# A change to a kernel

A Trainium2 kernel in raw Bass for eight cores. Each change is traced through the code before it is run; then its result is given, and at the end why.

## The inputs

From the reference program:

~~~python
kernel_name = 'mk_seq_postln_d1_jaxref_1024_e19dae'
def setup_inputs(seed: int = 0):
    np.random.seed(seed)
    _w = jnp.asarray
    def _L0_attn_setup():
        import jax, jax.numpy as jnp
        import numpy as np
        B, T, D, H = (4, 8192, 1024, 16)
        EPS = 1e-05
        key = jax.random.key(seed)
        ks = jax.random.split(key, 10)
        s = 1.0 / np.sqrt(D)
        return {'x': jax.random.normal(ks[0], (B, T, D), jnp.float32), 'Wq': jax.random.normal(ks[1], (D, D), jnp.float32) * s, 'bq': jax.random.normal(ks[2], (D,), jnp.float32) * 0.01, 'Wk': jax.random.normal(ks[3], (D, D), jnp.float32) * s, 'bk': jax.random.normal(ks[4], (D,), jnp.float32) * 0.01, 'Wv': jax.random.normal(ks[5], (D, D), jnp.float32) * s, 'bv': jax.random.normal(ks[6], (D,), jnp.float32) * 0.01, 'Wh': jax.random.normal(ks[7], (D, D), jnp.float32) * s, 'bh': jax.random.normal(ks[8], (D,), jnp.float32) * 0.01, 'gamma': jnp.ones((D,), jnp.float32), 'beta': jnp.zeros((D,), jnp.float32)}
    _L0_attn_in = _L0_attn_setup()
    def _L0_ffn_setup():
        import jax, jax.numpy as jnp
        import numpy as np
        EPS = 1e-05
        def _quantize(W):
            gamma = jnp.mean(jnp.abs(W))
            return jnp.clip(jnp.round(W / (gamma + EPS)), -1.0, 1.0)
        key = jax.random.key(seed)
        k_x, k_w1, k_b1, k_w2, k_b2 = jax.random.split(key, 5)
        n_embd = 1024
        d_ff = 4 * n_embd
        B, S = (4, 4096)
        bound1 = 1.0 / np.sqrt(n_embd)
        bound2 = 1.0 / np.sqrt(d_ff)
        x = jax.random.normal(k_x, (B, S, n_embd), dtype=jnp.float32)
        W1 = jax.random.uniform(k_w1, (d_ff, n_embd), jnp.float32, -bound1, bound1)
        b1 = jax.random.uniform(k_b1, (d_ff,), jnp.float32, -bound1, bound1)
        W2 = jax.random.uniform(k_w2, (n_embd, d_ff), jnp.float32, -bound2, bound2)
        b2 = jax.random.uniform(k_b2, (n_embd,), jnp.float32, -bound2, bound2)
        return {'x': x, 'W1': W1, 'b1': b1, 'W2': W2, 'b2': b2}
    _L0_ffn_in = _L0_ffn_setup()
    _d = {
        "L0_attn_x": _L0_attn_in["x"],
        "L0_attn_Wq": _L0_attn_in["Wq"],
        "L0_attn_bq": _L0_attn_in["bq"],
        "L0_attn_Wk": _L0_attn_in["Wk"],
        "L0_attn_bk": _L0_attn_in["bk"],
        "L0_attn_Wv": _L0_attn_in["Wv"],
        "L0_attn_bv": _L0_attn_in["bv"],
        "L0_attn_Wh": _L0_attn_in["Wh"],
        "L0_attn_bh": _L0_attn_in["bh"],
        "L0_attn_gamma": _L0_attn_in["gamma"],
        "L0_attn_beta": _L0_attn_in["beta"],
        "L0_ffn_W1": _L0_ffn_in["W1"],
        "L0_ffn_b1": _L0_ffn_in["b1"],
        "L0_ffn_W2": _L0_ffn_in["W2"],
        "L0_ffn_b2": _L0_ffn_in["b2"],
    }
    _x0 = _d["L0_attn_x"]
    _d["L0_attn_x"] = jax.random.normal(jax.random.fold_in(jax.random.key(seed), 1), (32, 2048, 1024), dtype=_x0.dtype)
    del _x0
    return _d
~~~

## The kernel

This version passes the check below. Parts that the changes do not touch are left out, as marked.

~~~python
import contextlib
import numpy as np
import concourse.bass as bass
import concourse.mybir as mybir
# ... lines 5 to 10 stand in the diff
P = 128
D = 1024
DC = D // P
H = 16
HD = 64
# ... lines 16 to 21 stand in the diff
BIAS = {"Wq": "bq", "Wk": "bk", "Wv": "bv", "Wh": "bh"}
# ... lines 23 to 31 stand in the diff
    w_d = {}
# ... lines 33 to 70 stand in the diff
        P_SP = es.enter_context(nc.psum_tensor("P_SP", [P, 512], F32))
        P_T0 = es.enter_context(nc.psum_tensor("P_T0", [P, 512], F32))
# ... lines 73 to 86 stand in the diff
        pe_tq, s_thi, t_free = sem("pe_tq"), sem("s_thi"), sem("t_free")
        v_wscaled, v_bcol, v_brow8, v_bhi, v_blo = (sem("v_wscaled"), sem("v_bcol"), sem("v_brow8"),
                                                    sem("v_bhi"), sem("v_blo"))
        v_var, s_std, v_nx = sem("v_var"), sem("s_std"), sem("v_nx")
        pe_k, pe_v, pe_a = sem("pe_k"), sem("pe_v"), sem("pe_a")
        v_sub, s_exp, v_vp, s_ehi, v_elo, s_vhi, v_vlo = (sem("v_sub"), sem("s_exp"), sem("v_vp"),
                                                          sem("s_ehi"), sem("v_elo"), sem("s_vhi"), sem("v_vlo"))
        v_asb, v_gabs = sem("v_asb"), sem("v_gabs")
# ... lines 95 to 119 stand in the diff
        def c_msq(y): return sm[:, 6 + y:7 + y]
        def c_var(y): return sm[:, 8 + y:9 + y]
        def c_rs2(y): return sm[:, 10 + y:11 + y]
        def c_bi2(y): return sm[:, 12 + y:13 + y]
        def c_max(y): return sm[:, 16 + 16 * y:32 + 16 * y]
        def c_sum(y): return sm[:, 48 + 16 * y:64 + 16 * y]
        def c_rcp(y): return sm[:, 80 + 16 * y:96 + 16 * y]
        GT0 = 112
# ... lines 128 to 138 stand in the diff
            return AW[:, base:base + n]
        def heads(ap):
            return ap.rearrange("p (h w) -> p h w", h=H)
        def per_head(col):
            return col.unsqueeze(2).broadcast_to([P, H, HD])
# ... lines 144 to 150 stand in the diff
            sp.dma_start(out=AR[8][0:1, :], in_=w_d["gamma"].unsqueeze(0)).then_inc(d_gamma, 16)
            sp.dma_start(out=AR[5][0:1, :], in_=w_d["beta"].unsqueeze(0)).then_inc(d_beta, 16)
            for wi, wn in enumerate(WNAMES):
                for oc in range(DC):
                    n = wi * DC + oc
                    if n == 0:
                        sp.wait_ge(v_bc, 2)
# ... lines 158 to 168 left out
            sp.wait_ge(v_blo, 5)
            for i in range(NT):
                if i >= 2:
                    sp.wait_ge(v_nx, i - 1)
                sp.dma_start(out=AR[i % 2][:, :], in_=rows(x_d, i)).then_inc(d_x[i % 2], 16)
            for i in range(NT):
                if i < 2:
                    sp.wait_ge(v_nx, NT)
# ... lines 177 to 202 stand in the diff
                    g.wait_ge(v_brow8, wi + 1)
                    if wi >= 1:
                        g.wait_ge(d_rowld, 16 * wi)
                    g.dma_start(out=row_d.rearrange("(a b) -> a b", a=8),
                                in_=AR[0][0:8, 0:128]).then_inc(d_rowst, 16)
                    g.wait_ge(d_rowst, 16 * (wi + 1))
                    if wi >= 1:
                        g.wait_ge(v_blo, wi)
# ... lines 211 to 220 left out
            for t in range(2 * FCN):
                if t == 0:
                    g.wait_ge(t_free, TQ_W)
                else:
                    g.wait_ge(v_gabs, t)
                tile = w1_tile(t) if t < FCN else w2_tile(t - FCN)
                g.dma_start(out=AR[8][:, :], in_=tile).then_inc(d_gw, 16)
# ... lines 228 to 236 stand in the diff
            tq = 0
            def finalize(y, var_done, std_done, n, dst_sc, dst_bi):
                v.tensor_scalar(out=c_mu(y), in0=c_s1(y), scalar1=1.0 / D, scalar2=None, op0=ALU.mult)
                v.drain()
                v.tensor_tensor(out=c_msq(y), in0=c_mu(y), in1=c_mu(y), op=ALU.mult)
                v.drain()
                v.scalar_tensor_tensor(out=c_var(y), in0=c_s2(y), scalar=1.0 / D, in1=c_msq(y),
                                       op0=ALU.mult, op1=ALU.subtract).then_inc(var_done, 1)
                v.wait_ge(std_done, n)
                v.reciprocal(out=dst_sc, in_=c_msq(y))
                v.drain()
                v.scalar_tensor_tensor(out=dst_bi, in0=c_mu(y), scalar=-1.0, in1=dst_sc,
                                       op0=ALU.mult, op1=ALU.mult)
                v.drain()
            def sums(src, tmp, y):
                v.tensor_tensor(out=tmp, in0=src, in1=src, op=ALU.mult)
                v.reduce_sum(out=c_s1(y), in_=src, axis=AX.X)
                v.drain()
                v.reduce_sum(out=c_s2(y), in_=tmp, axis=AX.X)
                v.drain()
# ... lines 257 to 267 left out
            for wi, wn in enumerate(WNAMES):
# ... lines 269 to 271 left out
                for oc in range(DC):
                    wb = AR[8 if oc % 2 == 0 else 3]
# ... lines 274 to 406 left out
            for j in range(NT):
# ... lines 408 to 420 left out
                v.wait_ge(pe_y, j + 1)
                v.tensor_tensor(out=AR[y][:, :], in0=AR[y][:, :], in1=P_V[:, :], op=ALU.add).then_inc(v_r1, 1)
                v.drain()
                sums(AR[y][:, :], AR[4 + y][:, :], y)
                finalize(y, v_var2, s_std2, j + 1, c_rs2(y), c_bi2(y))
                v.tensor_scalar(out=AR[4 + y][:, :], in0=AR[y][:, :], scalar1=c_rs2(y), scalar2=c_bi2(y),
# ... lines 427 to 504 stand in the diff
                a.wait_ge(var_done, n)
                a.activation(out=c_msq(y), in_=c_var(y), func=AF.Sqrt, bias=epsc,
                             scale=1.0).then_inc(std_done, 1)
# ... lines 508 to 519 left out
            def evac_hi(dst):
                nonlocal tq
                a.wait_ge(pe_tq, tq + 1)
                a.copy(out=dst, in_=PT[tq % 2][:, 0:512]).then_inc(s_thi, 1)
                tq += 1
# ... lines 525 to 549 left out
            for j in range(NT):
                y = j % 2
                a.wait_ge(v_qsub, j + 1)
                a.activation(out=AR[6 + y][:, :], in_=AR[6 + y][:, :], func=AF.Exp).then_inc(s_qexp, 1)
                for q in range(2):
                    evac_hi(q16[:, q * 512:(q + 1) * 512])
# ... lines 556 to 587 stand in the diff
                nonlocal tq
                if tq >= 2:
                    pe.wait_ge(t_free, tq - 1)
                for k, src in enumerate(srcs):
                    ins = pe.transpose(out=PT[tq % 2][:, k * 128:(k + 1) * 128], in_=src, identity=id32[:])
                ins.then_inc(pe_tq, 1)
                tq += 1
            def two_quads(t):
                for q in range(2):
                    quad([t[:, (4 * q + k) * 128:(4 * q + k + 1) * 128] for k in range(4)])
# ... lines 598 to 600 left out
            for i, row in enumerate((AR[8], AR[5])):
                if i == 1:
                    pe.wait_ge(v_bc, 1)
                for nh in range(2):
                    ins = pe.matmul(out=P_K[:, nh * 512:(nh + 1) * 512], lhsT=ones32[0:1, 0:128],
                                    rhs=row[0:1, nh * 512:(nh + 1) * 512], start=True, stop=True,
                                    skip_group_check=True)
# ... lines 608 to 622 left out
            def proj(dst, lhs_hi, lhs_lo, wn, done):
                slot, pw = WSLOT[wn], RPART[wn]
                for nh in range(2):
                    out = dst[:, nh * 512:(nh + 1) * 512]
                    first = True
                    for ws, lhs in ((slot, lhs_hi), (slot, lhs_lo), (slot + 1, lhs_hi)):
                        for kc in range(DC):
                            pe.matmul(out=out, lhsT=lhs[:, kc * 128:(kc + 1) * 128],
                                      rhs=wsl(ws, kc, nh * 512, 512), start=first, stop=False,
                                      skip_group_check=True)
# ... lines 633 to 681 left out
            for j in range(NT):
# ... lines 683 to 696 left out
                pe.wait_ge(t_free, TQ_A + 6 * (j + 1))
                pe.wait_ge(v_asb, b + 1)
                for c in range(DC):
                    for lo, ro in ((0, 0), (1024, 0), (0, 1024)):
                        ins = pe.matmul(out=P_V[:, c * 128:(c + 1) * 128],
                                        lhsT=q16[:, lo + c * 128:lo + c * 128 + 128],
                                        rhs=A_sb[:, b * 2048 + ro + c * 128:b * 2048 + ro + c * 128 + 128],
# ... lines 704 to 780 stand in the diff
                sync_program(h)
            @block.gpsimd
            def _(h):
                gpsimd_program(h)
            @block.vector
            def _(h):
                vector_program(h)
            @block.scalar
            def _(h):
                scalar_program(h)
            @block.tensor
            def _(h):
                tensor_program(h)
    return nc
def kernel(L0_attn_x, L0_attn_Wq, L0_attn_bq, L0_attn_Wk, L0_attn_bk,
# ... lines 796 to 798 left out
    NB, T, Dm = x.shape
    ncores = 8
    Bc = NB // ncores
    common = {
# ... lines 803 to 806 left out
        "Wv": np.ascontiguousarray(L0_attn_Wv, dtype=np.float32),
        "bv": np.ascontiguousarray(L0_attn_bv, dtype=np.float32),
        "Wh": np.ascontiguousarray(L0_attn_Wh, dtype=np.float32),
# ... lines 810 to 818 stand in the diff
    nc = build_nc(Bc, T)
    in_maps = [dict(common, x=np.ascontiguousarray(x[c * Bc:(c + 1) * Bc]))
               for c in range(ncores)]
    res = run_bass_kernel_spmd(nc, in_maps, core_ids=list(range(ncores)))
    return np.concatenate([r["out"] for r in res.results], axis=0)
~~~

## The check

Each version is built for the chip and then run in the instruction-level simulator with its race detector on. The run must end, and the outputs must be finite and agree with the reference within bounds. A version can fail by a data race, a semaphore race, a deadlock, NaN or inf, wrong values, a read of memory that it has not written, or a refusal by the build. The simulator fills memory that was never written with NaN and refuses most reads of bytes that still belong to an earlier tile.

## Change 1, to the kernel above

~~~diff
--- before.py
+++ after.py
@@ -5,6 +5,8 @@
 from concourse.bass_utils import run_bass_kernel_spmd
 F32 = mybir.dt.float32
 BF16 = mybir.dt.bfloat16
+F16 = mybir.dt.float16
+F8 = mybir.dt.float8e4
 AF = mybir.ActivationFunctionType
 ALU = mybir.AluOpType
 AX = mybir.AxisListType
@@ -16,6 +18,10 @@
 FF = 4096
 FCN = FF // P
 EPS = 1e-5
+NG = 16
+XS = 256.0
+XFW = 14 * 512
+NR = 2
 WNAMES = ("Wk", "Wv", "Wq", "Wh")
 WSLOT = {"Wk": 0, "Wv": 2, "Wq": 4, "Wh": 6}
 RPART = {"Wq": 0, "Wk": 32, "Wv": 64, "Wh": 96}
@@ -23,9 +29,9 @@
 def build_nc(B, T):
     TPB = T // P
     NT = B * TPB
-    NSUP = NT // 2
+    NSUP = NT // 4
     GPER = 2 * FCN // NT
-    assert T % 256 == 0 and 2 * FCN == GPER * NT
+    assert T % 512 == 0 and 2 * FCN == GPER * NT
     nc = bass.Bass("TRN2", target_bir_lowering=False)
     x_d = nc.dram_tensor("x", [B, T, D], F32, kind="ExternalInput").ap()
     ident_d = nc.dram_tensor("ident", [P, P], F32, kind="ExternalInput").ap()
@@ -33,38 +39,55 @@
     for nm, shp in [("Wq", [D, D]), ("bq", [D]), ("Wk", [D, D]), ("bk", [D]),
                     ("Wv", [D, D]), ("bv", [D]), ("Wh", [D, D]), ("bh", [D]),
                     ("gamma", [D]), ("beta", [D]),
-                    ("W1", [FF, D]), ("b1", [FF]), ("W2", [D, FF]), ("b2", [D])]:
+                    ("W1T", [D, FF]), ("b1", [FF]), ("W2T", [FF, D]), ("b2", [D])]:
         w_d[nm] = nc.dram_tensor(nm, shp, F32, kind="ExternalInput").ap()
     out_d = nc.dram_tensor("out", [B, T, D], F32, kind="ExternalOutput").ap()
     x2_d = nc.dram_tensor("x2scr", [B, T, D], F32, kind="Internal").ap()
     row_d = nc.dram_tensor("rowscr", [D], F32, kind="Internal").ap()
+    xform_d = nc.dram_tensor("xform", [NT // 2, P, XFW], F16, kind="Internal").ap()
     def rows(dram, i):
         b, r = i // TPB, (i % TPB) * P
         return dram[b, r:r + P, :]
     def w1_tile(t):
-        return w_d["W1"][t * P:(t + 1) * P, :]
+        return w_d["W1T"][(t // 4) * P:(t // 4 + 1) * P, (t % 4) * 1024:(t % 4 + 1) * 1024]
     def w2_tile(t):
-        return w_d["W2"][(t // 4) * P:(t // 4 + 1) * P,
-                         (t % 4) * 1024:(t % 4 + 1) * 1024]
+        return w_d["W2T"][t * P:(t + 1) * P, :]
     with contextlib.ExitStack() as es:
-        def sbuf(name, shape, dt):
-            return es.enter_context(nc.sbuf_tensor(name, shape, dt))
+        def place(at, tensors):
+            made = []
+            for name, shape, dt, size in tensors:
+                made.append(nc.alloc_sbuf_tensor_at(name, [P] + shape, dt, offset=at))
+                at += (size + 63) // 64 * 64
+            assert at <= nc.sbuf_usable_end, at
+            return made, at
+        base = (nc.sbuf_base + 63) // 64 * 64
+        (id32, ones32, b1c, sm, st_sc, st_bi, bnst, mv), base = place(base, [
+            ("id32", [P], F32, 512), ("ones32", [P], F32, 512), ("b1c", [FCN], F32, 128),
+            ("sm", [152], F32, 608), ("st_sc", [NT], F32, 4 * NT), ("st_bi", [NT], F32, 4 * NT),
+            ("bnst", [2, 12], F32, 96), ("mv", [2, 8], F32, 64)])
+        (AW, AR0, AR1, AR2, AR3, AR4, AR5, AR6, AR7, AR8, A16, A_sb, biasrows, B16, ones16, cb16), _ = place(
+            base, [("AW", [65536], BF16, 131072)]
+            + [(f"ar{i}", [1024], F32, 4096) for i in range(9)]
+            + [("a16", [4096], BF16, 8192), ("A_sb", [B * 2048], BF16, B * 4096),
+               ("biasrows", [4096], BF16, 8192), ("B16", [4096], BF16, 8192),
+               ("ones16", [256], BF16, 512), ("cb16", [4], BF16, 8)])
+        AR = [AR0, AR1, AR2, AR3, AR4, AR5, AR6, AR7, AR8]
+        (W1F, W2Q, HST, RING, XT, STG, XN0, XN1, RES0, RES1, SNAP, HC, T1B, b2b), _ = place(base, [
+            ("W1F", [7, 4, 2048], F8, 57344), ("W2Q", [FCN, 1024], F8, 32768),
+            ("HST", [NG, 2, 2, 256], BF16, 32768), ("RING", [NR, 2, 2, 256], BF16, NR * 2048),
+            ("XT", [56, 256], F16, 28672), ("STG", [14, 512], F16, 14336),
+            ("XN0", [1024], F32, 4096), ("XN1", [1024], F32, 4096),
+            ("RES0", [1024], F32, 4096), ("RES1", [1024], F32, 4096),
+            ("SNAP", [3, 256], F32, 3072), ("HC", [2, 4, 256], F32, 8192),
+            ("T1B", [512], F32, 2048), ("b2b", [1024], F32, 4096)])
+        XN, RES = (XN0, XN1), (RES0, RES1)
+        qbase = base + 57344 + 32768
+        (QL0, QL1, QL2, QL3, QLT, QA21), _ = place(qbase, [
+            ("QL0", [2048], F32, 8192), ("QL1", [2048], F32, 8192), ("QL2", [2048], F32, 8192),
+            ("QL3", [2048], F32, 8192), ("QLT", [2, 2048], BF16, 8192), ("QA21", [2048], F8, 2048)])
+        QL = (QL0, QL1, QL2, QL3)
         def sem(name):
             return es.enter_context(nc.semaphore(name))
-        AW = sbuf("AW", [P, 65536], BF16)
-        AR = [sbuf(f"ar{i}", [P, 1024], F32) for i in range(9)]
-        A16 = sbuf("a16", [P, 4096], BF16)
-        A_sb = sbuf("A_sb", [P, B * 2048], BF16)
-        biasrows = sbuf("biasrows", [P, 4096], BF16)
-        b1c = sbuf("b1c", [P, FCN], F32)
-        B16 = sbuf("B16", [P, 4096], BF16)
-        id32 = sbuf("id32", [P, P], F32)
-        ones16 = sbuf("ones16", [P, 256], BF16)
-        ones32 = sbuf("ones32", [P, P], F32)
-        cb16 = sbuf("cb16", [1, 4], BF16)
-        sm = sbuf("sm", [P, 152], F32)
-        st_sc = sbuf("st_sc", [P, NT], F32)
-        st_bi = sbuf("st_bi", [P, NT], F32)
         P_K = es.enter_context(nc.psum_tensor("P_K", [P, 1024], F32))
         P_V = es.enter_context(nc.psum_tensor("P_V", [P, 1024], F32))
         P_A = es.enter_context(nc.psum_tensor("P_A", [P, 512], F32))
@@ -73,14 +96,13 @@
         P_T1 = es.enter_context(nc.psum_tensor("P_T1", [P, 512], F32))
         PT = (P_T0, P_T1)
         P_O = (P_K, P_V)
-        GSL = (P_A, P_SP, P_T0, P_T1)
+        X_P, Y_P, Z_P = (P_A, P_SP), P_T0, P_T1
         d_ident, d_gamma, d_beta, d_b1 = sem("d_ident"), sem("d_gamma"), sem("d_beta"), sem("d_b1")
         d_w = (sem("d_w0"), sem("d_w1"))
         d_bias, d_rowst, d_rowld = sem("d_bias"), sem("d_rowst"), sem("d_rowld")
         d_brow = (sem("d_brow0"), sem("d_brow1"))
         d_x = (sem("d_x0"), sem("d_x1"))
         d_gw = sem("d_gw")
-        d_x2ld = (sem("d_x2ld0"), sem("d_x2ld1"), sem("d_x2ld2"), sem("d_x2ld3"))
         d_x2st = (sem("d_x2st0"), sem("d_x2st1"))
         d_out = (sem("d_out0"), sem("d_out1"))
         v_const, pe_bc, v_bc = sem("v_const"), sem("pe_bc"), sem("v_bc")
@@ -95,25 +117,27 @@
         v_nx2, pe_q, pe_h, v_qsub, s_qexp, v_qsm = (sem("v_nx2"), sem("pe_q"), sem("pe_h"), sem("v_qsub"),
                                                     sem("s_qexp"), sem("v_qsm"))
         pe_y, v_r1, v_var2, s_std2, v_x2 = sem("pe_y"), sem("v_r1"), sem("v_var2"), sem("s_std2"), sem("v_x2")
-        pe_gt, v_gs, v_cb, pe_cb = sem("pe_gt"), sem("v_gs"), sem("v_cb"), sem("pe_cb")
-        v_wq = sem("v_wq")
-        pe_g, s_relu, s_hhi, v_hlo, pe_o = sem("pe_g"), sem("s_relu"), sem("s_hhi"), sem("v_hlo"), sem("pe_o")
+        pe_gt, v_q, d_b2 = sem("pe_gt"), sem("v_q"), sem("d_b2")
+        d_q = (sem("d_q0"), sem("d_q1"), sem("d_q2"), sem("d_q3"))
+        d_xn, d_form, d_xt = (sem("d_xn0"), sem("d_xn1")), sem("d_form"), (sem("d_xt0"), sem("d_xt1"))
+        v_comb, s_fhi, v_flo = sem("v_comb"), sem("s_fhi"), sem("v_flo")
+        pe_p1, pe_p2, pe_p6, pe_p5, pe_p7, pe_p3, pe_p4 = (sem("pe_p1"), sem("pe_p2"), sem("pe_p6"), sem("pe_p5"),
+                                                           sem("pe_p7"), sem("pe_p3"), sem("pe_p4"))
+        s_1, s_2, s_3, s_h1, s_h21, s_h22 = (sem("s_1"), sem("s_2"), sem("s_3"), sem("s_h1"), sem("s_h21"),
+                                             sem("s_h22"))
+        v_c11, v_c22, v_c12, v_ring, v_store = sem("v_c11"), sem("v_c22"), sem("v_c12"), sem("v_ring"), sem("v_store")
+        pe_ring, pe_end = sem("pe_ring"), sem("pe_end")
+        d_res, g_b2 = (sem("d_res0"), sem("d_res1")), sem("g_b2")
         v_r2, v_var3, s_std3, v_o = sem("v_r2"), sem("v_var3"), sem("s_std3"), sem("v_o")
         nxT_hi = A16[:, 0:1024]
         nxT_lo = A16[:, 1024:2048]
         xT_hi = A16[:, 2048:3072]
         xT_lo = A16[:, 3072:4096]
-        x2T_hi = A16[:, 0:2048]
-        x2T_lo = A16[:, 2048:4096]
         ek16 = B16[:, 0:2048]
         v16 = B16[:, 2048:4096]
         q16 = B16[:, 0:2048]
         g128 = AR[4][:, :]
         be128 = AR[6][:, :]
-        def hT_hi(r):
-            return B16[:, 2048 + 512 * r:2048 + 512 * r + 256]
-        def hT_lo(r):
-            return B16[:, 2048 + 512 * r + 256:2048 + 512 * r + 512]
         def c_s1(y): return sm[:, 0 + y:1 + y]
         def c_s2(y): return sm[:, 2 + y:3 + y]
         def c_mu(y): return sm[:, 4 + y:5 + y]
@@ -128,11 +152,8 @@
         gacc = (sm[:, GT0:GT0 + 1], sm[:, GT0 + 1:GT0 + 2])
         gtmp2 = sm[:, GT0 + 2:GT0 + 3]
         bcolw = sm[:, 120:128]
-        c_gs = sm[0:1, 145:146]
-        c_c1 = sm[0:1, 146:147]
-        c128 = sm[:, 147:148]
-        negc = sm[:, 148:149]
-        c_d1 = sm[0:1, 150:151]
+        c128 = sm[:, 144:146]
+        negc = sm[:, 146:148]
         epsc = sm[:, 151:152]
         def wsl(slot, kc, lo, n):
             base = slot * 8192 + kc * 1024 + lo
@@ -144,7 +165,17 @@
         TQ_W = 4 * 2 * DC + 3
         TQ_A = TQ_W + 2 * NT
         TQ_B = TQ_A + 6 * NT
-        TQ_Q = TQ_B + 2 * 2 * FCN
+        F_P1, F_P2, F_P3, F_P4, F_P5, F_P6, F_P7 = range(7)
+        FORMS = (F_P5, F_P1, F_P6, F_P7, F_P3, F_P2, F_P4)
+        def tile_of(s, hi, sub):
+            return 4 * s + 2 * sub + hi
+        def quant_load(n):
+            if n < 16:
+                k, i = n // 4, n % 4
+                return w_d["W1T"][(k + 4 * (i // 2)) * P:(k + 4 * (i // 2) + 1) * P,
+                                  (i % 2) * 2048:(i % 2 + 1) * 2048]
+            c = 2 * (n - 16)
+            return w_d["W2T"][c * P:(c + 2) * P, :].rearrange("(c p) d -> p c d", p=P)
         WL = 2 * DC
         def sync_program(sp):
             sp.dma_start(out=id32[:], in_=ident_d).then_inc(d_ident, 16)
@@ -177,26 +208,43 @@
                 else:
                     sp.wait_ge(v_x2, i - 1)
                 sp.dma_start(out=AR[i % 2][:, :], in_=rows(x_d, i)).then_inc(d_x[i % 2], 16)
-            for t in range(2 * FCN):
-                if t < 2:
-                    sp.wait_ge(pe_y, NT)
-                else:
-                    sp.wait_ge(v_wq, t - 1)
-                tile = w1_tile(t) if t < FCN else w2_tile(t - FCN)
-                sp.dma_start(out=AR[8 if t % 2 == 0 else 3][:, :], in_=tile).then_inc(d_w[t % 2], 16)
+            sp.wait_ge(pe_y, NT)
+            sp.wait_ge(v_x2, NT)
+            sp.wait_ge(d_x2st[0], 16 * (NT // 2))
+            sp.wait_ge(d_x2st[1], 16 * (NT // 2))
+            for n in range(32):
+                if n >= 4:
+                    sp.wait_ge(v_q, n - 3)
+                dst = QL[n % 4][:, :] if n < 16 else QL[n % 4][:, :].rearrange("p (c d) -> p c d", c=2)
+                sp.dma_start(out=dst, in_=quant_load(n)).then_inc(d_q[n % 4], 16)
+            sp.wait_ge(v_q, 32)
+            sp.dma_start(out=b2b[:, :], in_=w_d["b2"].unsqueeze(0).broadcast_to([P, D])).then_inc(d_b2, 16)
+            def tokens_in(n):
+                if n >= 1:
+                    sp.wait_ge(v_flo, 7 * n)
+                for u in range(2):
+                    sp.dma_start(out=XN[u][:, :], in_=rows(x2_d, 2 * n + u)).then_inc(d_xn[u], 16)
+            def forms_out(n):
+                sp.wait_ge(v_flo, 7 * (n + 1))
+                sp.dma_start(out=xform_d[n], in_=STG[:, :, :].rearrange("p a b -> p (a b)")).then_inc(d_form, 16)
+            def forms_in(s):
+                for u in range(2):
+                    sp.wait_ge(d_form, 16 * (2 * s + u + 1))
+                    if u == 0 and s >= 1:
+                        sp.wait_ge(pe_p4, NG * s)
+                    sp.dma_start_transpose(out=XT[:, :, u * 128:(u + 1) * 128],
+                                           in_=xform_d[2 * s + u]).then_inc(d_xt[u], 16)
+            for n in range(2):
+                tokens_in(n)
+                forms_out(n)
             for s in range(NSUP):
-                p = s % 2
-                if s == 0:
-                    sp.wait_ge(v_x2, NT)
-                    sp.wait_ge(d_x2st[0], 16 * (NT // 2))
-                    sp.wait_ge(d_x2st[1], 16 * (NT // 2))
-                if s == 1:
-                    sp.wait_ge(v_wq, 2 * FCN)
-                if s >= 2:
-                    sp.wait_ge(v_o, 2 * (s - 1))
-                for u in range(2):
-                    sp.dma_start(out=AR[2 * p + u][:, :],
-                                 in_=rows(x2_d, 2 * s + u)).then_inc(d_x2ld[2 * p + u], 16)
+                if s + 1 < NSUP:
+                    tokens_in(2 * s + 2)
+                forms_in(s)
+                if s + 1 < NSUP:
+                    forms_out(2 * s + 2)
+                    tokens_in(2 * s + 3)
+                    forms_out(2 * s + 3)
         def gpsimd_program(g):
             for wi, wn in enumerate(WNAMES):
                 if wn != "Wh":
@@ -228,9 +276,23 @@
             for j in range(NT):
                 g.wait_ge(v_x2, j + 1)
                 g.dma_start(out=rows(x2_d, j), in_=AR[4 + j % 2][:, :]).then_inc(d_x2st[j % 2], 16)
-            for j in range(NT):
-                g.wait_ge(v_o, j + 1)
-                g.dma_start(out=rows(out_d, j), in_=AR[6 + j % 2][:, :]).then_inc(d_out[j % 2], 16)
+            g.wait_ge(v_q, 32)
+            g.wait_ge(d_b2, 16)
+            for e in range(NT):
+                s, hi, sub = e // 4, (e // 2) % 2, e % 2
+                if e >= 2:
+                    g.wait_ge(d_out[e % 2], 16 * (e // 2))
+                g.dma_start(out=RES[e % 2][:, :], in_=rows(x2_d, tile_of(s, hi, sub))).then_inc(d_res[e % 2], 16)
+                g.wait_ge(d_res[e % 2], 16 * (e // 2 + 1))
+                g.tensor_tensor(out=RES[e % 2][:, :], in0=RES[e % 2][:, :], in1=b2b[:, :],
+                                op=ALU.add).then_inc(g_b2, 1)
+                if e >= 1:
+                    s1, hi1, sub1 = (e - 1) // 4, ((e - 1) // 2) % 2, (e - 1) % 2
+                    g.wait_ge(v_o, e)
+                    g.dma_start(out=rows(out_d, tile_of(s1, hi1, sub1)),
+                                in_=RES[(e - 1) % 2][:, :]).then_inc(d_out[(e - 1) % 2], 16)
+            g.wait_ge(v_o, NT)
+            g.dma_start(out=rows(out_d, NT - 1), in_=RES[(NT - 1) % 2][:, :]).then_inc(d_out[(NT - 1) % 2], 16)
             g.wait_ge(d_out[0], 16 * (NT // 2))
             g.wait_ge(d_out[1], 16 * (NT // 2))
         def vector_program(v):
@@ -427,78 +489,130 @@
                                 op0=ALU.mult, op1=ALU.add).then_inc(v_x2, 1)
             v.wait_ge(d_x2st[0], 16 * (NT // 2))
             v.wait_ge(d_x2st[1], 16 * (NT // 2))
-            for wi in range(2):
-                v.wait_ge(pe_gt, wi + 1)
-                v.reduce_sum(out=c_gs, in_=P_SP[0:1, 128:256], axis=AX.X).then_inc(v_gs, 1)
-                v.drain()
-                v.tensor_scalar(out=c_c1, in0=c_gs, scalar1=0.5 / (FF * D), scalar2=0.5 * EPS,
-                                op0=ALU.mult, op1=ALU.add)
-                v.drain()
-                v.tensor_copy(out=cb16[0:1, 0:1], in_=c_c1)
-                v.drain()
-                v.tensor_tensor(out=c_d1, in0=c_c1, in1=cb16[0:1, 0:1], op=ALU.subtract)
-                v.drain()
-                v.tensor_copy(out=cb16[0:1, 1:2], in_=c_d1)
-                v.drain()
-                v.tensor_tensor(out=cb16[0:1, 2:3], in0=c_d1, in1=cb16[0:1, 1:2],
-                                op=ALU.subtract).then_inc(v_cb, 1)
-                v.wait_ge(pe_cb, wi + 1)
-                v.tensor_copy(out=c128, in_=P_SP[:, 0:1])
-                v.drain()
-                v.tensor_scalar(out=negc, in0=c128, scalar1=-1.0, scalar2=None, op0=ALU.mult)
-                v.drain()
-                for t in range(FCN):
-                    n = wi * FCN + t
-                    wb = AR[8 if n % 2 == 0 else 3]
-                    v.wait_ge(d_w[n % 2], 16 * (WL + n // 2 + 1))
-                    v.tensor_scalar(out=AR[5][:, :], in0=wb[:, :], scalar1=c128, scalar2=None, op0=ALU.is_gt)
-                    v.tensor_scalar(out=AR[6][:, :], in0=wb[:, :], scalar1=negc, scalar2=None, op0=ALU.is_lt)
+            v.wait_ge(pe_gt, 1)
+            v.tensor_scalar(out=c128, in0=P_SP[:, 0:2], scalar1=0.5 / (FF * D), scalar2=0.5 * EPS,
+                            op0=ALU.mult, op1=ALU.add)
+            v.drain()
+            v.tensor_scalar(out=negc, in0=c128, scalar1=-1.0, scalar2=None, op0=ALU.mult)
+            v.drain()
+            def ternary(n, wi, dst):
+                v.wait_ge(d_q[n % 4], 16 * (n // 4 + 1))
+                v.tensor_scalar(out=QLT[:, n % 2, :], in0=QL[n % 4][:, :], scalar1=negc[:, wi:wi + 1], scalar2=None,
+                                op0=ALU.is_lt)
+                v.drain()
+                v.scalar_tensor_tensor(out=dst, in0=QL[n % 4][:, :], scalar=c128[:, wi:wi + 1], in1=QLT[:, n % 2, :],
+                                       op0=ALU.is_gt, op1=ALU.subtract, saturate=False).then_inc(v_q, 1)
+            for k in range(4):
+                a11, a12, a22 = W1F[:, F_P1, k, :], W1F[:, F_P2, k, :], W1F[:, F_P4, k, :]
+                s4, s1, s2, s3 = W1F[:, F_P3, k, :], W1F[:, F_P5, k, :], W1F[:, F_P6, k, :], W1F[:, F_P7, k, :]
+                ternary(4 * k, 0, a11)
+                ternary(4 * k + 1, 0, QA21[:, :])
+                ternary(4 * k + 2, 0, a12)
+                ternary(4 * k + 3, 0, a22)
+                v.drain()
+                v.tensor_tensor(out=s1, in0=QA21[:, :], in1=a22, op=ALU.add, saturate=False)
+                v.tensor_tensor(out=s3, in0=a11, in1=QA21[:, :], op=ALU.subtract, saturate=False)
+                v.drain()
+                v.tensor_tensor(out=s2, in0=s1, in1=a11, op=ALU.subtract, saturate=False)
+                v.drain()
+                v.tensor_tensor(out=s4, in0=a12, in1=s2, op=ALU.subtract, saturate=False)
+            for n in range(16, 32):
+                c = 2 * (n - 16)
+                ternary(n, 1, W2Q[:, c:c + 2, :].rearrange("p c d -> p (c d)"))
+            v.drain()
+            xa, xb = XN0, XN1
+            def form_src(f):
+                return {F_P5: T1B[:, :], F_P1: xa[:, 0:512], F_P6: xa[:, 0:512], F_P7: xb[:, 0:512],
+                        F_P3: xb[:, 512:1024], F_P2: xa[:, 512:1024], F_P4: xa[:, 512:1024]}[f]
+            def combine(n, k):
+                f = FORMS[k]
+                if f == F_P5:
+                    v.wait_ge(d_xn[0], 16 * (n + 1))
+                    v.wait_ge(d_xn[1], 16 * (n + 1))
+                    v.tensor_tensor(out=T1B[:, :], in0=xb[:, 0:512], in1=xa[:, 0:512],
+                                    op=ALU.subtract).then_inc(v_comb, 1)
+                if f == F_P6:
+                    v.tensor_tensor(out=xa[:, 0:512], in0=xb[:, 512:1024], in1=T1B[:, :],
+                                    op=ALU.subtract).then_inc(v_comb, 1)
+                if f == F_P7:
+                    v.tensor_tensor(out=xb[:, 0:512], in0=xb[:, 512:1024], in1=xb[:, 0:512],
+                                    op=ALU.subtract).then_inc(v_comb, 1)
+                if f == F_P4:
+                    v.tensor_tensor(out=xa[:, 512:1024], in0=xa[:, 512:1024], in1=xa[:, 0:512],
+                                    op=ALU.subtract).then_inc(v_comb, 1)
+            def form_lo(n, k):
+                f = FORMS[k]
+                v.wait_ge(s_fhi, 7 * n + k + 1)
+                v.scalar_tensor_tensor(out=STG[:, 2 * f + 1, :], in0=form_src(f), scalar=XS,
+                                       in1=STG[:, 2 * f, :], op0=ALU.mult, op1=ALU.subtract).then_inc(v_flo, 1)
+                v.drain()
+            def make_form(n, k):
+                if k >= 1:
+                    form_lo(n, k - 1)
+                elif n >= 1:
+                    v.wait_ge(d_form, 16 * n)
+                if k < 7:
+                    combine(n, k)
+            for n in range(2):
+                for k in range(8):
+                    make_form(n, k)
+            def finish(e):
+                s, hi, sub = e // 4, (e // 2) % 2, e % 2
+                r = RES[e % 2]
+                v.wait_ge(g_b2, e + 1)
+                if hi == 0 and sub == 1:
+                    v.wait_ge(pe_ring, NG * (s + 1))
+                else:
+                    v.wait_ge(pe_end, 3 * s + 1 + hi * (1 + sub))
+                v.tensor_tensor(out=r[:, :], in0=r[:, :], in1=P_O[sub][:, :], op=ALU.add).then_inc(v_r2, 1)
+                v.drain()
+                for q in range(2):
+                    v.bn_stats(out=bnst[:, e % 2, 6 * q:6 * q + 6], in_=r[:, q * 512:(q + 1) * 512])
+                v.drain()
+                v.bn_aggr(out=mv[:, e % 2, 0:2], in_=bnst[:, e % 2, :]).then_inc(v_var3, 1)
+                v.wait_ge(s_std3, e + 1)
+                v.reciprocal(out=mv[:, e % 2, 3:4], in_=mv[:, e % 2, 2:3])
+                v.drain()
+                v.scalar_tensor_tensor(out=mv[:, e % 2, 4:5], in0=mv[:, e % 2, 0:1], scalar=-1.0,
+                                       in1=mv[:, e % 2, 3:4], op0=ALU.mult, op1=ALU.mult)
+                v.drain()
+                v.tensor_scalar(out=r[:, :], in0=r[:, :], scalar1=mv[:, e % 2, 3:4], scalar2=mv[:, e % 2, 4:5],
+                                op0=ALU.mult, op1=ALU.add).then_inc(v_o, 1)
+            for s in range(NSUP):
+                for g in range(NG):
+                    n = s * NG + g
+                    hc = HC[:, n % 2, :, :]
+                    v.wait_ge(pe_p2, n + 1)
+                    v.wait_ge(s_1, n + 1)
+                    v.tensor_tensor(out=hc[:, 0, :], in0=Y_P[:, 0:256], in1=SNAP[:, 0, :],
+                                    op=ALU.add).then_inc(v_c11, 1)
+                    if s + 1 < NSUP:
+                        make_form(2 * s + 2 + g // 8, g % 8)
+                    v.wait_ge(pe_p7, n + 1)
+                    v.wait_ge(s_3, n + 1)
+                    v.tensor_tensor(out=hc[:, 3, :], in0=Z_P[:, 0:256], in1=SNAP[:, 2, :],
+                                    op=ALU.add).then_inc(v_c22, 1)
+                    v.wait_ge(pe_p3, n + 1)
+                    v.tensor_tensor(out=hc[:, 1, :], in0=Z_P[:, 0:256], in1=SNAP[:, 1, :],
+                                    op=ALU.add).then_inc(v_c12, 1)
+                    ring = RING[:, n % NR, :, :, :]
+                    v.wait_ge(s_h22, n + 1)
+                    v.wait_ge(s_h21, n + 1)
+                    v.wait_ge(s_h1, n + 1)
+                    if n >= NR:
+                        v.wait_ge(pe_ring, n - NR + 1)
+                    v.tensor_copy(out=ring[:, 0, :, :], in_=hc[:, 0:4:2, :])
                     v.drain()
-                    if n >= 1:
-                        v.wait_ge(pe_tq, TQ_B + 2 * n)
-                    v.tensor_tensor(out=AR[7][:, :], in0=AR[5][:, :], in1=AR[6][:, :],
-                                    op=ALU.subtract).then_inc(v_wq, 1)
-                    for q in range(2):
-                        v.wait_ge(pe_tq, tq + 1)
-                        if wi == 0:
-                            dst = AW[:, :].rearrange("p (a b) -> p a b", b=4096)[
-                                :, 4 * q:4 * q + 4, t * 128:t * 128 + 128]
-                        else:
-                            si = 32 + (t % 4) * 8 + 4 * q
-                            dst = AW[:, :].rearrange("p (a b) -> p a b", b=1024)[
-                                :, si:si + 4, (t // 4) * 128:(t // 4) * 128 + 128]
-                        v.tensor_copy(out=dst, in_=PT[tq % 2][:, 0:512].rearrange(
-                            "p (a b) -> p a b", a=4)).then_inc(t_free, 1)
-                        tq += 1
-            def evac_x2():
-                nonlocal tq
-                for q in range(4):
-                    v.wait_ge(s_thi, tq - 3 - 4 * FCN + 1)
-                    v.tensor_tensor(out=x2T_lo[:, q * 512:(q + 1) * 512], in0=PT[tq % 2][:, 0:512],
-                                    in1=x2T_hi[:, q * 512:(q + 1) * 512], op=ALU.subtract).then_inc(t_free, 1)
-                    tq += 1
-            evac_x2()
-            for s in range(NSUP):
-                p = s % 2
-                for fc in range(FCN):
-                    r = fc % 4
-                    v.wait_ge(s_hhi, s * FCN + fc + 1)
-                    v.tensor_tensor(out=hT_lo(r), in0=AR[8][:, 256 * r:256 * r + 256], in1=hT_hi(r),
-                                    op=ALU.subtract).then_inc(v_hlo, 1)
-                if s + 1 < NSUP:
-                    evac_x2()
-                for sub in range(2):
-                    xs = AR[2 * p + sub]
-                    j = 2 * s + sub
-                    v.wait_ge(pe_o, (s + 1) * FCN)
-                    v.tensor_tensor(out=xs[:, :], in0=xs[:, :], in1=P_O[sub][:, :], op=ALU.add).then_inc(v_r2, 1)
+                    v.tensor_tensor(out=ring[:, 1, :, :], in0=hc[:, 0:4:2, :], in1=ring[:, 0, :, :],
+                                    op=ALU.subtract).then_inc(v_ring, 1)
+                    if g == 0 and s >= 1:
+                        v.wait_ge(pe_end, 3 * s)
+                    v.tensor_copy(out=HST[:, g, 0, :, :], in_=hc[:, 1:4:2, :])
                     v.drain()
-                    sums(xs[:, :], AR[4 + sub][:, :], sub)
-                    finalize(sub, v_var3, s_std3, j + 1, c_rs2(sub), c_bi2(sub))
-                    if j >= 2:
-                        v.wait_ge(d_out[sub], 16 * s)
-                    v.tensor_scalar(out=AR[6 + sub][:, :], in0=xs[:, :], scalar1=c_rs2(sub),
-                                    scalar2=c_bi2(sub), op0=ALU.mult, op1=ALU.add).then_inc(v_o, 1)
+                    v.tensor_tensor(out=HST[:, g, 1, :, :], in0=hc[:, 1:4:2, :], in1=HST[:, g, 0, :, :],
+                                    op=ALU.subtract).then_inc(v_store, 1)
+                for e in range(4 * s, 4 * s + 4):
+                    finish(e)
         def scalar_program(a):
             tq = 0
             def sqrt(y, var_done, n, std_done):
@@ -556,32 +670,52 @@
                 if j + 1 < NT:
                     evac_pair()
                 sqrt(y, v_var2, j + 1, s_std2)
-            tq += 4 * FCN
-            def evac_x2():
-                for q in range(4):
-                    evac_hi(x2T_hi[:, q * 512:(q + 1) * 512])
-            def relu(s, fc):
-                r = fc % 4
-                n = s * FCN + fc
-                a.wait_ge(pe_g, n + 1)
-                if n >= 4:
-                    a.wait_ge(v_hlo, n - 3)
-                a.activation(out=AR[8][:, 256 * r:256 * r + 256], in_=GSL[r][:, 0:256], func=AF.Relu,
-                             bias=b1c[:, fc:fc + 1], scale=1.0).then_inc(s_relu, 1)
-                a.drain()
-                if n >= 4:
-                    a.wait_ge(pe_o, n - 3)
-                a.copy(out=hT_hi(r), in_=AR[8][:, 256 * r:256 * r + 256]).then_inc(s_hhi, 1)
+            def form_hi(n, k):
+                f = FORMS[k]
+                src = {F_P5: T1B[:, :], F_P1: XN0[:, 0:512], F_P6: XN0[:, 0:512], F_P7: XN1[:, 0:512],
+                       F_P3: XN1[:, 512:1024], F_P2: XN0[:, 512:1024], F_P4: XN0[:, 512:1024]}[f]
+                a.wait_ge(v_comb, 4 * n + (1, 1, 2, 3, 3, 3, 4)[k])
+                if k == 0 and n >= 1:
+                    a.wait_ge(d_form, 16 * n)
+                a.activation(out=STG[:, 2 * f, :], in_=src, func=AF.Copy, scale=XS).then_inc(s_fhi, 1)
+            def sqrt3(e):
+                a.wait_ge(v_var3, e + 1)
+                a.activation(out=mv[:, e % 2, 2:3], in_=mv[:, e % 2, 1:2], func=AF.Sqrt, bias=epsc,
+                             scale=1.0).then_inc(s_std3, 1)
             a.wait_ge(d_b1, 16)
-            a.wait_ge(v_wq, 2 * FCN)
-            evac_x2()
+            for n in range(2):
+                for k in range(7):
+                    form_hi(n, k)
             for s in range(NSUP):
-                for fc in range(FCN):
-                    relu(s, fc)
-                if s + 1 < NSUP:
-                    evac_x2()
-                for sub in range(2):
-                    sqrt(sub, v_var3, 2 * s + sub + 1, s_std3)
+                for g in range(NG):
+                    n = s * NG + g
+                    xp = X_P[n % 2]
+                    hc = HC[:, n % 2, :, :]
+                    a.wait_ge(pe_p1, n + 1)
+                    if n >= 1:
+                        a.wait_ge(v_c11, n)
+                    a.copy(out=SNAP[:, 0, :], in_=xp[:, 0:256]).then_inc(s_1, 1)
+                    a.wait_ge(pe_p6, n + 1)
+                    if n >= 1:
+                        a.wait_ge(v_c12, n)
+                    a.copy(out=SNAP[:, 1, :], in_=xp[:, 0:256]).then_inc(s_2, 1)
+                    if s + 1 < NSUP and g % 8 < 7:
+                        form_hi(2 * s + 2 + g // 8, g % 8)
+                    a.wait_ge(pe_p7, n + 1)
+                    a.copy(out=SNAP[:, 2, :], in_=xp[:, 0:256]).then_inc(s_3, 1)
+                    a.wait_ge(v_c22, n + 1)
+                    a.activation(out=hc[:, 3, :], in_=hc[:, 3, :], func=AF.Relu, bias=b1c[:, NG + g:NG + g + 1],
+                                 scale=1.0 / XS).then_inc(s_h22, 1)
+                    a.wait_ge(pe_p4, n + 1)
+                    if n >= 2:
+                        a.wait_ge(v_ring, n - 1)
+                    a.activation(out=hc[:, 2, :], in_=xp[:, 0:256], func=AF.Relu, bias=b1c[:, NG + g:NG + g + 1],
+                                 scale=1.0 / XS).then_inc(s_h21, 1)
+                    a.wait_ge(v_c12, n + 1)
+                    a.activation(out=hc[:, 0:2, :], in_=hc[:, 0:2, :], func=AF.Relu, bias=b1c[:, g:g + 1],
+                                 scale=1.0 / XS).then_inc(s_h1, 1)
+                for e in range(4 * s, 4 * s + 4):
+                    sqrt3(e)
         def tensor_program(pe):
             tq = 0
             def quad(srcs):
@@ -704,77 +838,83 @@
                                         start=False, stop=(c == DC - 1 and ro == 1024),
                                         skip_group_check=True)
                 ins.then_inc(pe_y, 1)
-            for wi in range(2):
-                if wi == 0:
-                    pe.wait_ge(v_gabs, 2 * FCN)
-                    pe.wait_ge(v_x2, NT)
-                else:
-                    pe.wait_ge(v_gs, 1)
-                    pe.wait_ge(v_wq, FCN)
-                pe.transpose(out=P_SP[0:1, 128:256], in_=gacc[wi], identity=id32[:]).then_inc(pe_gt, 1)
-                pe.wait_ge(v_cb, wi + 1)
-                for k in range(3):
-                    ins = pe.matmul(out=P_SP[:, 0:1], lhsT=ones16[0:1, 0:128], rhs=cb16[0:1, k:k + 1],
-                                    start=k == 0, stop=k == 2, skip_group_check=True)
-                ins.then_inc(pe_cb, 1)
-                for t in range(FCN):
-                    pe.wait_ge(v_wq, wi * FCN + t + 1)
-                    two_quads(AR[7])
-            def transpose_x2(s):
-                p = s % 2
-                for u in range(2):
-                    pe.wait_ge(d_x2ld[2 * p + u], 16 * (s // 2 + 1))
-                if s >= 1:
-                    pe.wait_ge(s_relu, s * FCN)
-                for q in range(4):
-                    quad([src[:, c * 128:(c + 1) * 128]
-                          for c in (2 * q, 2 * q + 1) for src in (AR[2 * p], AR[2 * p + 1])])
-            def hidden(s, fc):
-                r = fc % 4
-                n = s * FCN + fc
-                if fc == 0:
-                    pe.wait_ge(t_free, TQ_Q + 4 * (s + 1))
-                if n >= 4:
-                    pe.wait_ge(s_relu, n - 3)
-                for kc in range(DC):
+            pe.wait_ge(v_gabs, 2 * FCN)
+            pe.matmul(out=P_SP[:, 0:2], lhsT=ones32[:, :], rhs=sm[:, GT0:GT0 + 2], start=True,
+                      stop=True).then_inc(pe_gt, 1)
+            def product(f, g, out, start, stop, done):
+                for kc in range(4):
                     for part in range(2):
-                        x2t = (x2T_hi, x2T_lo)[part]
-                        ins = pe.matmul(out=GSL[r][:, 0:256],
-                                        lhsT=AW[:, kc * 4096 + fc * 128:kc * 4096 + fc * 128 + 128],
-                                        rhs=x2t[:, kc * 256:(kc + 1) * 256],
-                                        start=(kc == 0 and part == 0), stop=(kc == DC - 1 and part == 1),
-                                        skip_group_check=True)
-                ins.then_inc(pe_g, 1)
-            transpose_x2(0)
-            for s in range(NSUP):
-                for fc in range(4):
-                    hidden(s, fc)
-                for sub in range(2):
-                    if s >= 1:
-                        pe.wait_ge(v_r2, 2 * (s - 1) + sub + 1)
-                    for nh in range(2):
-                        for lo in range(2):
-                            pe.matmul(out=P_O[sub][:, nh * 512:(nh + 1) * 512], lhsT=ones16[96:97, 0:128],
-                                      rhs=biasrows[96:97, 2048 + lo * 1024 + nh * 512:
-                                                   2048 + lo * 1024 + nh * 512 + 512],
-                                      start=lo == 0, stop=False, tile_position=(96, 0),
-                                      skip_group_check=True)
-                for fc in range(FCN):
-                    r = fc % 4
-                    pe.wait_ge(v_hlo, s * FCN + fc + 1)
-                    for sub in range(2):
-                        for ring in (hT_hi(r), hT_lo(r)):
+                        ins = pe.matmul(out=out[:, 0:256], lhsT=W1F[:, f, kc, g * 128:(g + 1) * 128],
+                                        rhs=XT[:, (2 * f + part) * 4 + kc, :],
+                                        start=start and kc == 0 and part == 0,
+                                        stop=stop and kc == 3 and part == 1, skip_group_check=True)
+                ins.then_inc(done, 1)
+            def second_lo(s, g, frm, to):
+                n = s * NG + g
+                if frm == 0:
+                    pe.wait_ge(v_ring, n + 1)
+                    if g == 0 and s >= 1:
+                        pe.wait_ge(v_r2, 4 * s)
+                for m in range(frm, to):
+                    sub, ft, part, nh = m // 8, m // 4 % 2, m // 2 % 2, m % 2
+                    ins = pe.matmul(out=P_O[sub][:, nh * 512:(nh + 1) * 512],
+                                    lhsT=RING[:, n % NR, part, ft, sub * 128:(sub + 1) * 128],
+                                    rhs=W2Q[:, g + NG * ft, nh * 512:(nh + 1) * 512],
+                                    start=g == 0 and ft == 0 and part == 0,
+                                    stop=g == NG - 1 and ft == 1 and part == 1, skip_group_check=True)
+                    if m == 7 and g == NG - 1:
+                        ins.then_inc(pe_end, 1)
+                    if m == 15:
+                        ins.then_inc(pe_ring, 1)
+            def second_hi(s, sub):
+                if sub == 0:
+                    pe.wait_ge(v_store, NG * (s + 1))
+                pe.wait_ge(v_r2, 4 * s + sub + 1)
+                for g in range(NG):
+                    for ft in range(2):
+                        for part in range(2):
                             for nh in range(2):
                                 ins = pe.matmul(out=P_O[sub][:, nh * 512:(nh + 1) * 512],
-                                                lhsT=ring[:, sub * 128:sub * 128 + 128],
-                                                rhs=AW[:, 32768 + fc * 1024 + nh * 512:
-                                                       32768 + fc * 1024 + nh * 512 + 512],
-                                                start=False, stop=(fc == FCN - 1), skip_group_check=True)
-                    ins.then_inc(pe_o, 1)
-                    if fc + 4 < FCN:
-                        hidden(s, fc + 4)
-                if s + 1 < NSUP:
-                    transpose_x2(s + 1)
+                                                lhsT=HST[:, g, part, ft, sub * 128:(sub + 1) * 128],
+                                                rhs=W2Q[:, g + NG * ft, nh * 512:(nh + 1) * 512],
+                                                start=g == 0 and ft == 0 and part == 0,
+                                                stop=g == NG - 1 and ft == 1 and part == 1,
+                                                skip_group_check=True)
+                ins.then_inc(pe_end, 1)
+            pe.wait_ge(v_q, 32)
+            for s in range(NSUP):
+                for u in range(2):
+                    pe.wait_ge(d_xt[u], 16 * (s + 1))
+                for g in range(NG):
+                    n = s * NG + g
+                    xp = X_P[n % 2]
+                    if n >= 2:
+                        pe.wait_ge(s_h21, n - 1)
+                    product(F_P1, g, xp, True, False, pe_p1)
+                    if n >= 1:
+                        pe.wait_ge(v_c11, n)
+                    product(F_P2, g, Y_P, True, True, pe_p2)
+                    if g >= 2:
+                        second_lo(s, g - 2, 0, 4)
+                    pe.wait_ge(s_1, n + 1)
+                    product(F_P6, g, xp, False, False, pe_p6)
+                    if n >= 1:
+                        pe.wait_ge(v_c12, n)
+                    product(F_P5, g, Z_P, True, False, pe_p5)
+                    if g >= 2:
+                        second_lo(s, g - 2, 4, 8)
+                    pe.wait_ge(s_2, n + 1)
+                    product(F_P7, g, xp, False, False, pe_p7)
+                    if g >= 2:
+                        second_lo(s, g - 2, 8, 16)
+                    pe.wait_ge(v_c22, n + 1)
+                    product(F_P3, g, Z_P, False, True, pe_p3)
+                    pe.wait_ge(s_3, n + 1)
+                    product(F_P4, g, xp, False, True, pe_p4)
+                second_lo(s, NG - 2, 0, 16)
+                second_lo(s, NG - 1, 0, 16)
+                second_hi(s, 0)
+                second_hi(s, 1)
         with nc.Block() as block:
             @block.sync
             def _(h):
@@ -810,9 +950,9 @@
         "bh": np.ascontiguousarray(L0_attn_bh, dtype=np.float32),
         "gamma": np.ascontiguousarray(L0_attn_gamma, dtype=np.float32),
         "beta": np.ascontiguousarray(L0_attn_beta, dtype=np.float32),
-        "W1": np.ascontiguousarray(L0_ffn_W1, dtype=np.float32),
+        "W1T": np.ascontiguousarray(np.asarray(L0_ffn_W1, dtype=np.float32).T),
         "b1": np.ascontiguousarray(L0_ffn_b1, dtype=np.float32),
-        "W2": np.ascontiguousarray(L0_ffn_W2, dtype=np.float32),
+        "W2T": np.ascontiguousarray(np.asarray(L0_ffn_W2, dtype=np.float32).T),
         "b2": np.ascontiguousarray(L0_ffn_b2, dtype=np.float32),
         "ident": np.eye(128, dtype=np.float32),
     }
~~~

### Trace

1. The diff, hunk by hunk.
 - Constants: F16, F8, NG=16, XS=256, XFW=7168, NR=2; NSUP becomes NT//4. With B=4 and T=2048, NT=64, NSUP=16, GPER=1.
 - DRAM: W1T, W2T, `xform`; new tile functions.
 - SBUF: `place` puts a persistent set, the old set and two new overlapping sets at fixed offsets.
 - PSUM names X_P=(P_A,P_SP), Y_P=P_T0, Z_P=P_T1; new semaphores; `c128`, `negc` two columns wide.
 - sync: quantiser loads, b2 broadcast, token loads, form stores, transposing loads.
 - gpsimd: residual load, b2 add, output store.
 - vector: thresholds, ternary, forms, combines, ring/store split, `finish`.
 - scalar: form_hi, snapshots, relus, sqrt3.
 - tensor: one sum matmul, seven products, second layer. The host transposes W1 and W2.

2. Space, in bytes. Persistent: 512+512+128+640+256+256+128+64 = 2496. Old set: 131072+36864+8192+16384+8192+8192+512+64 = 209472. Together 211968 above `sbuf_base`. The Trainium skill gives about 208 KiB usable (212992), leaving 1024 for the base. The base value is not printed. The new set is 203776, smaller. The old allocation was already about 211.7 KB, so the growth is some 256 bytes. No refusal is shown.

3. Overlays, as offsets. W1F 0–57344, W2Q to 90112, HST to 122880 and RING to 126976 lie in AW. XT 126976–155648 covers the end of AW and AR0–AR5. STG covers AR6–AR8 and part of A16. XN, RES, SNAP, HC, T1B and b2b cover A16, A_sb, biasrows and B16. QL0–3 equal HST; QLT and QA21 cover RING and the start of XT. Can old readers still be live? sync waits `pe_y, NT`, `v_x2, NT` and both full `d_x2st` counts before its first load. Every ternary waits `d_q`. XN, XT, b2b and RES writes follow `v_q, 32`. The last QLT read is the instruction that raises v_q to 32, and QA21's last read precedes it with a drain between. Closed.

4. Thresholds. `lhsT=ones32[:, :], rhs=sm[:, GT0:GT0 + 2]` puts both total sums on all partitions; PE waits `v_gabs, 2 * FCN` = 64. Filling all of ones32 is in left-out lines 257–267. Result 0.5·mean+0.5·EPS is the rounding threshold. w1_tile covers 8×4 blocks and w2_tile 32 blocks: every element once. The dropped `v_x2` wait is not needed here: nothing uses P_SP before this matmul, and PE's second-pass `t_free` waits already cover Vector's last add into `gacc`, which follows the last `v_gabs`.

5. Ternary. Load n≥4 waits `v_q, n - 3`, the reader of n-4 in the same slot; vector waits `16 * (n // 4 + 1)`. n=31: c=30, rows 3840–4095, inside W2T. For n<16, i=0,1,2,3 give F-low/D-low, F-high/D-low, F-low/D-high and both high: a11, A21, a12, a22, as stored. Sums have magnitude at most 4, exact in fp8. Drains separate s1, s2 and s4. The fp8-with-16-bit matmul pairing and `saturate=False` are new; the Trainium skill states no prohibition for mixed non-fp32 operands, so a builder objection remains unproved.

6. Does the seven-product algebra hold? With T1=B12−B11, P6 uses B22−T1, P7 uses B22−B12, and P4 uses B21−T2, the negative of Winograd's T4. C11=P1+P2; C12=P1+P6+P5+P3; C21=P1+P6+P7+A22(B21−T2); C22=P1+P6+P7+P5. The PSUM order P1, P6, P7, P4 with snapshots after the first three gives exactly these. S1=A21+A22, S2=S1−A11, S3=A11−A21 and S4=A12−S2 match the code.

7. Forms overwritten too soon? P6 overwrites `xa[:, 0:512]` at k=2. `form_lo(n, 1)` comes first, waits s_fhi 7n+2 and drains, so both P1 reads are done. P7 overwrites xb low after T1. P4 overwrites xa high at k=6 after form_lo 5. Scalar's v_comb offsets (1,1,2,3,3,3,4) match the four combines. `tokens_in(n)` waits v_flo 7n. STG is rewritten only after `d_form, 16 * n`, and forms_out(n) waits v_flo 7(n+1), so one store is in flight. For n=2, vector at s=0, g=0 waits d_form 32, already demanded by stores 0 and 1. Closed.

8. Transpose. STG row 2f+part of 512 is four 128 blocks, so block (2f+part)·4+kc of 56 lands where `product` reads it. F16 is a 2-byte type, the source is 128 rows, the destination is SBUF, issued from SP: the Trainium skill's DMA transpose terms hold. Only SP transposes, so no second stream exists. XT reuse waits `pe_p4, NG * s`; n=16 of super 1 therefore cannot read a half-replaced XT, given d_xt 32.

9. Does sync deadlock? At s=0: tokens_in(2) needs v_flo 14 from the prelude; forms_in(0) needs d_form 32; forms_out(2) needs v_flo 21, reached at vector g=7. tokens_in(3) follows, and vector g=8 waits d_form 48 and d_xn 64, both obtainable. At g, form_lo k-1 waits for scalar's previous g, and scalar's form_hi waits for a combine at the same g placed before vector's pe_p7 wait. PE reaches P7 from s_2, issued before form_hi. No cycle. At s=15 nothing further is made.

10. Product pipeline at n=0, 17, 255. X_P reuse waits s_h21 n-1 (17: value 16, group 15's reader). Y_P waits v_c11 n and Z_P waits v_c12 n, the preceding readers. P6 waits s_1, P7 s_2, P4 s_3, P3 v_c22. Each PSUM read is thus bracketed in its bank. SNAP 0 and 1 wait the prior c11 and c12; SNAP2 follows scalar's earlier v_c22 wait. HC slot n%2: scalar's h21 waits `v_ring, n - 1`, covering the n-2 readers; vector has waited s_h1 for n-2. At 255 the last waits want 256, supplied by 16·16 groups.

11. RING with two slots: is there a circular wait? Vector n waits pe_ring n-1, supplied by second_lo(n-2), which PE issues during n before P3. That second_lo needs v_ring n-1 from vector n-2. After g=15, PE runs groups 14 and 15; vector g=15 needed only second_lo(13). For s=1, g=0, group 16 needs pe_ring 15, already given. Closed.

12. P_O and outputs. pe_end rises three times per super; finish waits 3s+1, then pe_ring 16(s+1), 3s+2, 3s+3. second_hi(sub) waits `v_r2, 4 * s + sub + 1`, so P_O[sub] has been read; the next super waits v_r2 4s. finish of sub 0 reads P_K banks while PE writes P_V banks. HST reuse waits pe_end 3s. hc[0:4:2] holds low tokens C11, C21; hc[1:4:2] high tokens, with biases g and NG+g.

13. RES. gpsimd load e=2 waits d_out[0] 16, whose store was issued in iteration 1 after v_o 1; `g_b2` e+1 is raised before the wait on v_o e, so vector is not starved. The final store is tile 63, and final waits are 512 on each d_out. bn_stats takes 512 columns twice, all 12 bnst columns written, with drains before aggregation and scaling. sqrt3 is ordered by v_var3 and s_std3.

14. No fault follows from the printed lines. The riskiest access is XT's reload, together with the two-slot RING; `pe.wait_ge(d_xt[u], 16 * (s + 1))`, sync's `pe_p4` wait and vector's `pe_ring` wait close them. Residual doubt is builder acceptance of mixed fp8 operands, the 3-D transpose output and overlapping fixed placement, plus the left-out lines. The forecast is a pass.

Verdict before the run: it passes the check (chance of passing: 77 in 100).

### Result

The version passed the check. It also gave the right result on a Trainium2 chip.

## Why change 1 passed

A near version failed with a data race:

~~~text
RaceCondition: Single-core race (core 0)
WRITE(QLT_85) without proper synchronization with prior op READ(QLT_85) which is DVE instruction #2983, but this WRITE is only synchronized with DVE instructions through #2982.
Prior Instruction I-7459 : DVE TensorScalarPtr out=[dt.float8e4@W1F_67_set:[[57344, 128], [1, 2048]]] in=[dt.float32@QL0_81_set:[[2048, 128], [1, 2048]], dt.float32@sm_46_set+144:[[152, 128], [1, 1]], dt.bfloat16@QLT_85_set:[[2048, 128], [1, 2048]]] op0=AluOpType.is_gt reverse0=False op1=AluOpType.subtract reverse1=False apply_transpose=False is_tensor_scalar_addr=False is_scalar_tensor_tensor=True is_tensor_tensor_scan=False negate_second_output=False  update:S[v_q]++1
[cut]
~~~

From that version to this one:

~~~diff
--- before.py
+++ after.py
@@ -85,5 +85,5 @@
         (QL0, QL1, QL2, QL3, QLT, QA21), _ = place(qbase, [
             ("QL0", [2048], F32, 8192), ("QL1", [2048], F32, 8192), ("QL2", [2048], F32, 8192),
-            ("QL3", [2048], F32, 8192), ("QLT", [2048], BF16, 4096), ("QA21", [2048], F8, 2048)])
+            ("QL3", [2048], F32, 8192), ("QLT", [2, 2048], BF16, 8192), ("QA21", [2048], F8, 2048)])
         QL = (QL0, QL1, QL2, QL3)
         def sem(name):
@@ -498,8 +498,8 @@
             def ternary(n, wi, dst):
                 v.wait_ge(d_q[n % 4], 16 * (n // 4 + 1))
-                v.tensor_scalar(out=QLT[:, :], in0=QL[n % 4][:, :], scalar1=negc[:, wi:wi + 1], scalar2=None,
+                v.tensor_scalar(out=QLT[:, n % 2, :], in0=QL[n % 4][:, :], scalar1=negc[:, wi:wi + 1], scalar2=None,
                                 op0=ALU.is_lt)
                 v.drain()
-                v.scalar_tensor_tensor(out=dst, in0=QL[n % 4][:, :], scalar=c128[:, wi:wi + 1], in1=QLT[:, :],
+                v.scalar_tensor_tensor(out=dst, in0=QL[n % 4][:, :], scalar=c128[:, wi:wi + 1], in1=QLT[:, n % 2, :],
                                        op0=ALU.is_gt, op1=ALU.subtract, saturate=False).then_inc(v_q, 1)
             for k in range(4):
~~~

The place most easily broken is the scratch tile `QLT` in `ternary`. Each call writes it with `tensor_scalar`, drains, then reads it in `scalar_tensor_tensor`; nothing in the call drains after that read.

In the near version, `QLT` is one slot, so call n+1 overwrites it with no drain after call n's read, except where a `k` ends. The message shows this: I-7459, DVE #2983, reads `QLT`, writes `W1F` from `QL0` and raises `v_q`, while the later WRITE is synchronized only through #2982, one instruction short. The writer's line is cut, but only the `tensor_scalar` in `ternary` writes `QLT`, and the next call's is the first after that read. Its own `v.wait_ge(d_q[n % 4], 16 * (n // 4 + 1))` waits for a load and does not order it after that read.

Here `QLT[:, n % 2, :]` alternates two slots of 2048 BF16 elements, 8192 bytes in all. Call 1 writes slot 1 and drains; that `v.drain()` stands after call 0's read, so call 2 may rewrite slot 0. The same holds for every n through 31.

The rule, from the message and the code, is that the detector requires ordering even between two DVE instructions on one queue. The Trainium skill warns that queue order alone does not make same-engine read-after-write safe; this is write-after-read. Whether the near version harms a chip was not run.

The trace in hindsight. The forecast was right, but the deciding place was not traced: step 3 closes only the last `QLT` read, and step 5 checks load slots, values and the drains around s1, s2 and s4, never the slot alternation. Step 14 names XT and RING as riskiest; their closures hold, but the near run failed at `QLT`.

Step 2: "some 256 bytes" is 280 by the printed unpadded old sizes: 211688 to 211968.

Steps 6 to 13 recount correctly. Step 4 leaned on left-out lines for `ones32`, and step 2 on an unprinted base. The result settles that space, the mixed fp8 operands, the transpose output and the overlapping placement are accepted.

To carry over. When a Vector helper called in a loop reuses scratch, check the write-after-read between consecutive calls: find the explicit drain, or the wait that covers the read, that lies between the last read of a slot and its next write, or the alternation of slots that puts one there.
